# A change to a kernel

A Trainium2 kernel in raw Bass. Each change is traced through the code before it is run; then its result is given, and at the end why.

## The inputs

From the reference program:

~~~python
kernel_name = 'mk_macaron_d1_jaxref_r4_24a286'
~~~

The reference program's inputs, by name, type and shape:

~~~text
L0_attn_x: float32 [2, 2048, 256]
L0_attn_Wq: float32 [256, 256]
L0_attn_bq: float32 [256]
L0_attn_Wk: float32 [256, 256]
L0_attn_bk: float32 [256]
L0_attn_Wv: float32 [256, 256]
L0_attn_bv: float32 [256]
L0_attn_Wo: float32 [256, 256]
L0_attn_bo: float32 [256]
L0_ffn_gate_w: float32 [16, 256]
L0_ffn_Wg: float32 [16, 512, 256]
L0_ffn_Wu: float32 [16, 512, 256]
L0_ffn_Wd: float32 [16, 256, 512]
L0_ffn_Ws_g: float32 [512, 256]
L0_ffn_Ws_u: float32 [512, 256]
L0_ffn_Ws_d: float32 [256, 512]
~~~

## The kernel

This version passes the check below. Parts that the changes do not touch are left out, as marked.

~~~python
from contextlib import ExitStack
import numpy as np
B, S, D = 2, 2048, 256
N = B * S
P = 128
NT = N // P
TPB = S // P
NQ = NT // 4
E, F = 16, 512
CAP = S * 2 // E
H, HD = 16, 16
VW = HD + 1
DC = D // P
# ... lines 14 to 33 left out
class Signal:
# ... lines 35 to 39 left out
    def done(self, ins):
        self.part(ins, self.by)
    def bump(self, eng):
        eng.sem_inc(self.sem, self.by)
        self.total += self.by
    def at(self, n):
        return self.sem, self.base + int(n * self.by)
    def wait(self, eng, n):
        if n > 0:
            eng.wait_ge(*self.at(n))
class Steps:
    def __init__(self, sem, names):
        self.sem, self.names, self.K = sem, names, len(names)
        self.at = {n: k for k, n in enumerate(names)}
        assert len(self.at) == self.K
        self.next = 0
    def value(self, name, i, d=0):
        c = self.at[name] + 1 + d * self.K
        return i * self.K + c
    def wait(self, eng, name, i, d=0):
        v = self.value(name, i, d)
        if isinstance(v, int) and v <= 0:
            return
        eng.wait_ge(self.sem, v)
    def done(self, ins, name):
        assert self.names[self.next] == name, (self.names[self.next], name)
        self.next = (self.next + 1) % self.K
        ins.then_inc(self.sem, 1)
    def skip(self, eng, i, names):
        first = self.at[names[0]]
        v = i * self.K + first
        if v > 0:
            eng.wait_ge(self.sem, v)
# ... lines 73 to 75 left out
        eng.sem_inc(self.sem, len(names))
def passes(eng, n, body, tail=1):
# ... lines 78 to 86 left out
        self.bank = (0.0, 0.0)
        self.mode, self.S, self.V, self.P, self.free = None, 0, 0, 0, 0
        self.exps, self.scored, self.valued, self.masked = [], [], [], []
        self.ended, self.begin = {}, None
        self.before, self.step = None, None
    def occupy(self, k, until):
        self.bank = (until, self.bank[1]) if k == 0 else (self.bank[0], until)
    def then(self, *step):
        o = Order()
        o.pe, o.act, o.pool, o.bank = self.pe, self.act, self.pool, self.bank
        o.mode, o.S, o.V, o.P, o.free = self.mode, self.S, self.V, self.P, self.free
        o.exps, o.scored, o.valued, o.masked = list(self.exps), list(self.scored), list(self.valued), list(self.masked)
        o.ended = dict(self.ended)
        o.before, o.step = self, step
        return o
class Planner:
# ... lines 103 to 124 left out
        u, at = o.S, o.pe
# ... lines 126 to 135 left out
        n.S, n.mode = u + 1, "S"
        self.exponentials(n)
        return n
    def values(self, o):
        i = o.V
        if i >= self.NI or self.source[i] >= len(o.exps):
            return None
        at = max(o.pe, o.exps[self.source[i]] + self.FREED)
        if self.mask_of[i] is not None:
            if self.mask_of[i] >= len(o.masked):
                return None
            at = max(at, o.masked[self.mask_of[i]] + self.MASK_OUT)
        if i in self.first:
            at = max(at, o.bank[self.first[i] % 2])
        n = o.then("V", self.window(o))
        start = at if o.mode == "V" else max(at, o.pe + self.DRAIN)
        n.pe = start + 2 * (self.VALUES * self.share[i] + self.ROWS)
        n.valued.append(n.pe)
        n.V, n.mode = i + 1, "V"
        if i in self.final:
            n.occupy(self.final[i] % 2, n.pe + self.COPY)
            n.ended[self.final[i]] = self.window(o)
        self.exponentials(n)
        return n
# ... lines 160 to 170 left out
        n.pe, n.mode, n.P, n.free = max(o.pe + self.DRAIN, o.bank[j % 2]) + self.PIECE, "P", k + 1, w
# ... lines 172 to 177 left out
        for _ in range(self.ring):
# ... lines 179 to 223 left out
class Program:
# ... lines 225 to 237 left out
        self.shift = dram("shift", [B * H, 2, S])
# ... lines 239 to 243 left out
        at = self.nc.sbuf_base + -self.nc.sbuf_base % 32
# ... lines 245 to 248 left out
    def settle(self, eng):
        eng.sem_inc(self.settled, 1)
    def scope(self):
        st = ExitStack()
        nc = self.nc
        tag = f"{nc.next_id()}_"
        st.sb = lambda name, shape, dt=self.f32: st.enter_context(nc.sbuf_tensor(tag + name, shape, dt))
        st.ps = lambda name, shape, dt=self.f32: st.enter_context(nc.psum_tensor(tag + name, shape, dt))
        st.sem = lambda name: st.enter_context(nc.semaphore(tag + name))
        st.steps = lambda name, names: Steps(st.sem(name), names)
        return st
    def head_rows(self, a, b):
        return self.qk[a].rearrange("(b n h) s -> b n h s", b=B, h=H)[b]
    def load_stack(self, eng, dst, a, b, head, sem):
        tab, ds = self.head_rows(a, b), self.bass.ds
        for lo, n in ((0, 2 * HD), (2 * HD, HD)) if a == 0 else ((0, HD), (HD, 2 * HD)):
            eng.dma_start(dst[lo:lo + n, :].bitcast(self.f32), tab[0:n, ds(head - b * H, 1), :]).then_inc(sem, 16)
# ... lines 266 to 269 left out
    def load_constants(self, st):
# ... lines 271 to 273 left out
        self.ones = st.sb("ones", [P, P], self.bf16)
# ... lines 275 to 287 left out
        self.eps = st.sb("eps", [P, 1])
        self.token_of = st.sb("token_of", [P, TPB, E], self.f16)
        self.lead = st.sb("lead", [P, 2, 4])
        self.settled = st.sem("settled")
# ... lines 292 to 299 left out
        with self.scope() as t, nc.Block() as blk:
# ... lines 301 to 303 left out
            def _(sp):
                def load_x(q):
                    self.counter(f"x{q}", 16).done(sp.dma_start(self.first_x[:, q, :, :], self.ins["x"].rearrange("(q t p) d -> q p t d", t=4, p=P)[q]))
                load_x(0)
                sp.dma_start(self.ident[:, :], self.ins["c_ident"]).then_inc(s_id, 16)
                sp.dma_start(raw[:, :], self.ins["c_masks"]).then_inc(s_in, 16)
                sp.dma_start(self.bits[:, :], self.ins["c_bits"]).then_inc(s_in, 16)
                sp.dma_start(gate[:, :, :], self.ins["gate_wT"].rearrange("(c p) e -> p c e", p=P)).then_inc(s_gate, 16)
                sp.dma_start(route[:, :], self.ins["c_route"]).then_inc(s_id, 16)
                for q in range(1, EARLY):
                    load_x(q)
                sp.wait_ge(s_id, 32)
            @blk.vector
            def _(dve):
                dve.memset(self.ones32[:, :], 1.0)
                dve.memset(self.eps[:, :], EPS)
                dve.memset(self.gate[:, :, :].bitcast(self.f32), 0.0).then_inc(s_cast, 1)
                dve.wait_ge(s_in, 32)
                for k, m in enumerate((self.tri, self.ones)):
                    dve.tensor_copy(m[:, :], raw[:, k * P:(k + 1) * P])
                dve.tensor_copy(self.powers[:, :], self.bits[:, :])
                dve.wait_ge(s_gate, 16)
                dve.wait_ge(s_cast, 1)
                at = 3 * 2 * E
                dve.tensor_copy(self.gate[:, :, at:at + E], gate[:, :, :]).then_inc(s_cast, 1)
                dve.wait_ge(s_id, 32)
                dve.tensor_copy(self.same_expert[:, :], same_expert)
                for tt in range(TPB):
                    dve.tensor_scalar(self.token_of[:, tt, :], self.place.to_broadcast([P, E]), float(tt * P), None, ALU.add)
                dve.wait_ge(s_cast, 2)
                dve.tensor_tensor(self.gate[:, :, at + E:at + 2 * E], gate[:, :, :], self.gate[:, :, at:at + E].bitcast(self.f32),
                                  ALU.subtract).then_inc(s_cast, 1)
                dve.wait_ge(s_cast, 3)
    def ffn(self, x, out, first=0, ready=0, lead=False):
        nc, ALU, ACT, AX, bass = self.nc, self.ALU, self.ACT, self.AX, self.bass
        f32, f32r, bf16 = self.f32, self.f32r, self.bf16
        J, NI, W = NQ, NQ + E, 4 * P
        KN = 6
        with self.scope() as t, nc.Block() as blk:
# ... lines 343 to 366 left out
            std, rstd, shift = (t.sb(n_, [P, 2, 4]) for n_ in ("std", "rstd", "shift"))
# ... lines 368 to 372 left out
            pX, pC = t.ps("pX", [P, W]), t.ps("pC", [P, W])
# ... lines 374 to 405 left out
            s_LT, s_L, s_turned, s_T, s_G, s_U, s_D, s_tot, s_rpe = (sig("pe_" + n_) for n_ in
# ... lines 407 to 570 left out
            def _(sp):
# ... lines 572 to 618 left out
            def _(t_):
# ... lines 620 to 762 left out
            def _(a):
# ... lines 764 to 873 left out
            def _(v):
# ... lines 875 to 946 left out
                def low(s, f):
                    i = s - 1
                    v.wait_ge(*s_hh.at(4 * i + f + 1))
                    s_hl.done(v.tensor_tensor(hT[1][:, i % 2, f, :], hf[:, f % 2, :], hT[0][:, i % 2, f, :].bitcast(f32), ALU.subtract))
# ... lines 951 to 1016 left out
                for s in range(1, J + 1):
                    side(s, "b")
                    mul(s, 0)
                    if s == 1:
                        v.wait_ge(*s_turned.at(1))
# ... lines 1022 to 1103 left out
            def _(g):
# ... lines 1105 to 1172 left out
        for made in self.signals.values():
            made.base = made.total
    def projections(self, st, x):
# ... lines 1176 to 1184 stand in the diff
            xq = lambda q: xq_ring[:, q % 3 - 1, :, :] if q > 1 and q % 3 else self.lead_x[q % 3][:, :, :]
            xn = t.sb("xn", [P, 2, 4, D])
            st6, mv = t.sb("st6", [P, 2, 4, 6]), t.sb("mv", [P, 2, 4, 2])
            std, rstd, shift = (t.sb(n_, [P, 2, 4]) for n_ in ("std", "rstd", "shift"))
# ... lines 1189 to 1196 stand in the diff
            squares = t.sb("squares", [P, 6, W], bf16)
            norm, top = t.sb("norm", [P, J // 2]), t.sb("top", [P, 1])
            best, prod = t.sb("best", [1, 2]), t.sb("prod", [1, 1])
            zero, warm = self.sq_at("zero", [B * H, 512], f32), t.sb("warm", [1, 1])
            pX = t.ps("pX", [P, DC, W])
            pQ = t.ps("pQ", [P, 3, W])
            pV = t.ps("pV", [P, 2, 2, D])
            pN = t.ps("pN", [P, W])
# ... lines 1205 to 1209 left out
            s_T, s_Q, s_V, s_N, s_tt = (sig("proj_pe_" + n_) for n_ in ("T", "Q", "V", "N", "top"))
            s_std, s_xn, s_xh, s_sq, s_hi, s_ve = (sig("proj_act_" + n_) for n_ in ("std", "xn", "xh", "sq", "hi", "v"))
            s_set, s_st6, s_mv, s_rstd, s_shift, s_xl, s_turn, s_norm, s_top, s_flag = (
# ... lines 1213 to 1224 stand in the diff
                def store(n):
                    q, a_ = n // 2, n % 2
                    if n < POOL_LOW:
                        sp.wait_ge(*s_lo.at(n + 1))
                    else:
                        sp.wait_ge(*s_last.at(n - POOL_LOW + 1))
                    bb, cc = q // (J // B), q % (J // B)
                    dst = self.qk[a_].rearrange("(b n p) s -> b p n s", n=4, b=B)[bb]
                    from_ = both[:, n % KS, :, :, :].rearrange("p h u w -> p (h u) w").bitcast(f32)
                    self.s_rows[n % KS].done(sp.dma_start(dst[:, :, cc * W:(cc + 1) * W], from_))
                s_c.done(sp.dma_start(bias[:, :], self.ins["b_rows"]))
                for k in range(S // W):
                    if k == 1:
                        load(2)
                    part = slice(k * W, (k + 1) * W)
                    s_trig[min(k, 1)].done(sp.dma_start(trig[:, :, part], self.ins["c_rope"][:, :, part]))
                sp.wait_ge(*s_clear.at(1))
                s_zero.done(sp.dma_start(self.shift.rearrange("h c (k s) -> h (c k) s", s=512),
                                         zero[:, :].unsqueeze(1).to_broadcast([B * H, 2 * S // 512, 512])))
                load(3)
                for q in range(J):
                    if q + 4 < J:
                        load(q + 4)
                    for half_ in range(2):
                        store(2 * q + half_)
                        if (q, half_) in HEAD_AFTER:
                            hh = HEAD_AFTER.index((q, half_))
                            sp.wait_ge(*s_clear.at(3))
# ... lines 1253 to 1260 stand in the diff
                        s_xl.wait(t_, 2 * (q - 1) + c + 1)
                        for j in range(4):
                            m = t_.transpose(pX[:, c, j * P:(j + 1) * P], xn[:, q % 2, j, c * P:(c + 1) * P], self.ident[:, :])
                        s_T.done(m)
                def rows(n):
# ... lines 1266 to 1271 stand in the diff
                                          xT[0][:, q % 2, c, :], xT[1][:, q % 2, c, :], c == 0, c == DC - 1)
                    s_Q.done(m)
                def first_rows():
# ... lines 1275 to 1279 left out
                    for c in range(DC):
# ... lines 1281 to 1288 stand in the diff
                            for c in range(DC):
                                m = self.product3(t_, pV[:, r, j, :], xT[0][:, q % 2, c, tok], xT[1][:, q % 2, c, tok],
                                                  w[0][:, c, 2 * D:], w[1][:, c, 2 * D:], c == 0, c == DC - 1)
                        s_V.done(m)
                def norms(q):
                    t_.wait_ge(*s_sq.at(4 * (q + 1)))
                    s_norm.wait(t_, q // 2)
                    for a_ in range(2):
                        at = 64 * a_ + 32 * (q % 2)
                        for u in range(2):
                            m = t_.matmul(pN[at:at + 32, :], head_of[:, :], squares[:, (4 * q + 2 * a_ + u) % 6, :], start=u == 0, stop=u == 1)
                    s_N.done(m)
                for j in range(4):
                    t_.wait_ge(*(s_n0.at(j + 1) if j < 3 else s_xn.at(1)))
                    for c in range(DC):
                        m = t_.transpose(pX[:, c, j * P:(j + 1) * P], xn[:, 0, j, c * P:(c + 1) * P], self.ident[:, :])
# ... lines 1305 to 1307 left out
                for q in range(J):
# ... lines 1309 to 1315 left out
                    if q + 1 < J:
# ... lines 1317 to 1328 stand in the diff
                    s_std.done(a.activation(std[:, q % 2, :], mv[:, q % 2, :, 1], ACT.Sqrt, bias=self.eps[:, :]))
# ... lines 1330 to 1338 left out
                def columns(q):
                    s_V.wait(a, 2 * (q - 1))
                    for c in range(DC):
# ... lines 1342 to 1348 stand in the diff
                def high(n):
# ... lines 1350 to 1357 stand in the diff
                        for j in range(2):
                            m = a.activation(dst[:, j, :, 0:HD], pV[:, r, j, :].rearrange("p (h w) -> p h w", w=HD), ACT.Copy)
                        s_ve.done(m)
# ... lines 1361 to 1364 left out
                for q in range(J):
                    square(4 * q)
                    square(4 * q + 1)
                    if q >= 1:
                        high(2 * q - 1)
# ... lines 1370 to 1372 left out
                        columns(q + 1)
# ... lines 1374 to 1386 stand in the diff
                    else:
# ... lines 1388 to 1399 left out
                def scale(q):
# ... lines 1401 to 1404 left out
                    s_shift.done(v.scalar_tensor_tensor(shift[:, q % 2, :], mv[:, q % 2, :, 0], -1.0, rstd[:, q % 2, :],
                                                        ALU.mult, ALU.mult))
                def low_columns(q):
                    for c in range(DC):
                        v.wait_ge(*s_xh.at(2 * q + c + 1))
                        s_xl.done(v.tensor_tensor(xT[1][:, q % 2, c, :], pX[:, c, :], xT[0][:, q % 2, c, :].bitcast(f32), ALU.subtract))
                def rotate(n):
                    q, u, k = n // 4, n % 2, n // 2 % 3
                    v.wait_ge(*s_Q.at(n + 1))
# ... lines 1414 to 1420 stand in the diff
                                                   trig[:, cs, at:at + W], ALU.add, ALU.mult)
                    s_turn.done(m)
# ... lines 1423 to 1427 left out
                with nc.allow_low_precision(reason="zeros and ones"):
                    s_set.done(v.tensor_reduce(head_of[:, 0:H], self.ident[:, :].rearrange("p (w h) -> p h w", h=H), AX.X, ALU.add))
# ... lines 1430 to 1432 left out
                for q in range(J):
                    rotate(4 * q)
                    rotate(4 * q + 1)
                    if q + 2 < J:
                        statistics(q + 2)
# ... lines 1438 to 1445 stand in the diff
                    v.wait_ge(*s_hi.at(n + 1))
# ... lines 1447 to 1470 stand in the diff
                s_clear.done(g.memset(heads[:, :, :, HD:HD + 1], 1.0))
                g.wait_ge(*s_xn.at(2))
                s_clear.done(g.memset(self.sk[:, 0, :, :].bitcast(f32), 1.0))
                def turned(n):
                    k = n % 3
                    g.wait_ge(*s_turn.at(2 * (n + 1)))
                    g.tensor_tensor(turns[k][:, 0, :], turns[k][:, 0, :], turns[k][:, 2, :], ALU.subtract)
                    s_y.done(g.tensor_tensor(turns[k][:, 1, :], turns[k][:, 1, :], turns[k][:, 3, :], ALU.add))
                def low(n):
                    g.wait_ge(*s_hi.at(n + 1))
                    s_lo.done(g.tensor_tensor(half[1][:, n % KS, :, :], turns[n % 3][:, 0:2, :],
                                              half[0][:, n % KS, :, :].bitcast(f32), ALU.subtract))
                for n in range(2 * J - 1):
# ... lines 1484 to 1489 stand in the diff
        s_w.done(sp.dma_start(self.qkv_raw[:, :, 2 * D:], self.ins["WvT"].rearrange("(c p) f -> p c f", p=P)))
    def exact_shift(self):
# ... lines 1492 to 1498 stand in the diff
            ident = t.sb("ident", [P, P], self.bf16)
            mx = t.sb("mx", [P, TPB])
            halves = t.sb("halves", [TPB, 2, P], self.f32r)
# ... lines 1502 to 1506 left out
            pe_h = self.own.steps("pe_head", ["turned"])
# ... lines 1508 to 1513 stand in the diff
                eng.end_ifs()
            def heads(eng, body):
# ... lines 1516 to 1524 stand in the diff
                        self.s_ld[0][pair].wait(sp, 1)
                    def head(b, h):
                        sp.wait_ge(s_go, h + 1)
                        self.load_stack(sp, qa, 0, b, h, s_ld)
                        self.load_stack(sp, ka, 1, b, h, s_ld)
                        dve_h.wait(sp, "lo", h)
                        sp.dma_start(self.shift.rearrange("h c (t p) -> h t c p", p=P)[h],
                                     halves[:, :, :].bitcast(self.f32)).then_inc(s_st, 16)
                    heads(sp, head)
                    sp.wait_ge(s_st, 16 * B * H)
                    for h in range(4):
# ... lines 1536 to 1552 stand in the diff
                        v.wait_ge(s_ld, 64 * h + 64)
# ... lines 1554 to 1563 left out
                        dve_h.done(v.tensor_scalar(halves[:, 0, :], pM[:, 0:P], -1.0, None, ALU.mult), "hi")
                        dve_h.wait(v, "hi", h)
                        dve_h.done(v.scalar_tensor_tensor(halves[:, 1, :], pM[:, 0:P], -1.0,
                                                          halves[:, 0, :].bitcast(self.f32), ALU.mult, ALU.subtract), "lo")
                        v.wait_ge(s_st, 16 * h + 16)
# ... lines 1569 to 1576 stand in the diff
                    def head(b, h):
                        with t_.Fori(0, TPB) as q:
                            dve_t.wait(t_, "query", h * TPB + q)
                            for c in range(S // 512):
                                o = pS[:, c * 512:(c + 1) * 512]
                                t_.matmul(o, qc[:, :], ka[:, c * 512:(c + 1) * 512], start=True, stop=False)
                                m = t_.matmul(o, ident[:, :], mask[:, bass.ds(q * -P + (OFF + c * 512), 512)],
                                              start=False, stop=True)
                            pe_t.done(m, "scores")
# ... lines 1586 to 1592 stand in the diff
            for n in range(ROWS_RING):
                self.s_rows[n].wait(sp, self.stored(2 * NQ // B if g < 4 else 2 * NQ, n))
        head = g * 4 + hh
        for a_, dst in enumerate((self.sq, self.sk)):
            for lo, n in ((0, 2 * HD), (2 * HD, HD)) if a_ == 0 else ((0, HD), (HD, 2 * HD)):
                loaded.part(sp.dma_start(dst[base + lo:base + lo + n, k, pair, cols].bitcast(self.f32),
                                         self.head_rows(a_, head // H)[0:n, head % H, cols]), 16)
# ... lines 1600 to 1602 left out
        at = 64 * (hh % 2) + 3 * HD
        return self.sq[at:at + 2, g % 2, hh // 2, :].bitcast(self.f32)
    def load_shift(self, sp, g, hh):
        self.s_ld[g % 2][hh // 2].part(sp.dma_start(self.shift_rows(g, hh), self.shift[g * 4 + hh]), 16)
    def attention(self, x, out):
# ... lines 1608 to 1611 left out
        KR = 3 * HD + 2
# ... lines 1613 to 1619 stand in the diff
            tO, yq = t.sb("tO", [P, 512]), t.sb("yq", [P, 512])
# ... lines 1621 to 1624 left out
            var, half_var, root, square, shift = (t.sb(n_, [P, 4]) for n_ in ("var", "half_var", "root", "square", "shift"))
# ... lines 1626 to 1721 left out
                ("copy", "rs", "y", "yq", "free", "yT", "w", "xb"))
# ... lines 1723 to 1730 stand in the diff
                    sp.wait_ge(*s_free.at(place[m, 1, 1] + 1))
# ... lines 1732 to 1741 left out
                for n in range(ROWS_RING):
                    self.s_rows[n].wait(sp, self.stored(2 * NQ, n))
# ... lines 1744 to 1756 left out
                for w in range(NW):
# ... lines 1758 to 1763 left out
                    if w == ahead_at:
                        sp.wait_ge(*s_S.at(over[NG - 2] + 1))
                        for q in range(AHEAD):
# ... lines 1767 to 1774 stand in the diff
                    return sk[rows, g % 2, h, kt * P:(kt + 1) * P], sq[rows, g % 2, h, lo:(qb + 1) * 512]
                arrived = set()
                def here(j, h):
                    g = blocks[j][0]
                    if (g, h) not in arrived:
                        arrived.add((g, h))
                        self.s_ld[g % 2][h].wait(t_, g // 2 + 1)
                    if (g, blocks[j][1]) == (0, QB // 2) and "rest" not in arrived:
                        arrived.add("rest")
                        t_.wait_ge(*self.s_rest.at(1))
                def scores(u):
                    kind, a_, b_ = units[u]
                    s_exp.wait(t_, u - RING + 1)
                    to = pS[:, u % RING, :, :]
                    if kind == "pair":
                        j, kt = whole[a_ // 2]
                        here(j, a_ % 2)
                        for e in range(2):
                            key, query = operands(j, kt, a_ % 2, e, blocks[j][1] * 512)
                            m = t_.matmul(to[:, e, :], key, query, start=True, stop=True)
                    else:
                        j, kt = a_, 4 * blocks[a_][1]
                        parts = [(b_, 1, slice(0, 384)), (b_, 3, slice(384, 512))] if b_ < 2 else [(h, 2, slice(256 * h, 256 * h + 256)) for h in range(2)]
                        for h, c, cols in parts:
                            here(j, h)
                            for e in range(2):
                                key, query = operands(j, kt + c, h, e, blocks[j][1] * 512 + c * P)
                                m = t_.matmul(to[:, e, cols], key, query, start=True, stop=True)
                    s_S.done(m)
                def values(n):
                    j, what, s = items[n]
                    g, qb = blocks[j]
                    if what == "whole":
                        kt, off, wd = whole[s][1], 0, 512
                        t_.wait_ge(*s_exp.at(unit_of[2 * s + 1] + 1))
                        from_ = lambda e: pr[:, (4 * s + e) % (4 * NR), :]
# ... lines 1811 to 1818 stand in the diff
                        assert off == 0
                        s_copy.wait(t_, j - 1)
                        s_free.wait(t_, max([place[p] + 1 for p, i in piece_behind.items() if i % 2 == j % 2 and i < j], default=0))
                    for e in range(GH):
                        at = ((g % GB) * GH + e) * VW
                        m = t_.matmul(pO[e * 32:(e + 1) * 32, j % 2, off:off + wd], vres[:, (g // GB) * TPB + kt, at:at + 32],
                                      from_(e), start=n == first[j], stop=n == final[j])
                    s_O.done(m)
                def project(m_, c, r):
# ... lines 1828 to 1830 left out
                    if (m_, c, r) in late:
                        t_.wait_ge(*s_exp.at(NU))
                        to = at_end(m_, c, r)
                    else:
                        s_free.wait(t_, n_)
                        t_.wait_ge(*s_copy.at(piece_behind[m_, c, r] + 1))
                        to = pO[:, piece_behind[m_, c, r] % 2, :]
                    for q in range(2):
                        tok = slice((2 * r + q) * P, (2 * r + q + 1) * P)
# ... lines 1840 to 1845 stand in the diff
                for w in range(NW):
                    if w + RING < NU:
                        scores(w + RING)
                    while n < len(items) and slot[n] == w:
                        values(n)
                        n += 1
                    if w in piece_at:
                        project(*piece_at[w])
# ... lines 1854 to 1863 stand in the diff
                            s_O.wait(a, item_no[whole[s - NR][0], "whole", s - NR] + 1)
                        at = 2 * (a_ % (2 * NR))
                        to = pr[:, at:at + 2, :]
# ... lines 1867 to 1889 stand in the diff
# ... lines 1890 to 1892 left out
                def heads_of(j, part=slice(0, 16), again=0):
                    g, qb = blocks[j]
                    c = (g % GB) // 2
                    if j == 0:
                        for k in range(ROWS_RING):
                            self.s_rows[k].wait(v, self.stored(2 * NQ, k))
# ... lines 1899 to 1923 left out
                def add(m, c, r):
# ... lines 1925 to 1929 left out
                    from_ = at_end(m, c, r) if (m, c, r) in late else pO[:, piece_behind[m, c, r] % 2, :]
# ... lines 1931 to 1945 left out
                def inverse_root():
                    link(v.tensor_scalar(var[:, :], mv[:, :, 1], EPS, None, ALU.add))
                    link(v.tensor_scalar(half_var[:, :], var[:, :], -0.5, None, ALU.mult))
                    link(v.tensor_scalar(seed[:, :], var[:, :].bitcast(self.i32), 1, None, ALU.logical_shift_right))
                    link(v.tensor_scalar(root[:, :].bitcast(self.i32), seed[:, :], -1.0, float(0x5f3759df), ALU.mult, ALU.add))
                    for _ in range(4):
                        link(v.tensor_tensor(square[:, :], root[:, :], root[:, :], ALU.mult))
                        link(v.tensor_tensor(square[:, :], square[:, :], half_var[:, :], ALU.mult))
                        link(v.scalar_tensor_tensor(root[:, :], square[:, :], 1.5, root[:, :], ALU.add, ALU.mult))
                    link(v.scalar_tensor_tensor(shift[:, :], mv[:, :, 0], -1.0, root[:, :], ALU.mult, ALU.mult))
                def normalize(m):
                    s_out[m % 4].wait(v, m // 4 + 1)
# ... lines 1958 to 1963 stand in the diff
# ... lines 1964 to 1976 left out
                    if n in piece_at:
                        add(*piece_at[n])
# ... lines 1979 to 1988 left out
                for again in range(2):
                    heads_of(j, slice(8 * again, 8 * again + 8), again)
# ... lines 1991 to 1996 stand in the diff
            assert nc_at(self.nc) == self.stage_at
            self.sq_at, self.sk_at = (self.region(st, n_, 32 * 1024) for n_ in ("sq", "sk"))
# ... lines 1999 to 2001 left out
            self.vres = st.sb("vres", [P, NT, H * VW + 16])
            self.rows_at = self.region(st, "rows", 32 * 1024)
            assert nc_at(self.nc) == self.stage_at + XQ_AT + 32 * 1024
            self.unsafe = st.sb("unsafe", [1, 1], self.i32)
# ... lines 2006 to 2014 stand in the diff
        prog.own, prog.signals = st, {}
        prog.load_constants(st)
# ... lines 2017 to 2019 left out
def layout(inputs):
# ... lines 2021 to 2023 left out
    masks = np.concatenate([p[:, None] <= p[None, :], np.ones((P, P))], 1).astype(np.float32)
# ... lines 2025 to 2063 left out
~~~

## The check

Each version is built for the chip and then run in the instruction-level simulator with its race detector on. The run must end, and the outputs must be finite and agree with the reference within bounds. A version can fail by a data race, a semaphore race, a deadlock, NaN or inf, wrong values, a read of memory that it has not written, or a refusal by the build. The simulator fills memory that was never written with NaN and refuses most reads of bytes that still belong to an earlier tile.

## Change 1, to the kernel above

~~~diff
--- before.py
+++ after.py
@@ -1176,9 +1176,11 @@
         nc, ALU, ACT, bass, AX = self.nc, self.ALU, self.ACT, self.bass, self.AX
         f32, f32r, bf16, sig = self.f32, self.f32r, self.bf16, self.counter
         J, W, KS = NQ, 4 * P, ROWS_RING
-        with self.scope() as t, nc.Block() as blk:
+        with self.scope() as t:
             w = self.lead_w
             trig = t.sb("trig", [P, 2, S])
+            turn_pair = t.sb("turn_pair", [P, 2, 4, W])
+            turn_last = t.sb("turns", [P, 4, W])
             bias = t.sb("bias", [P, 4])
             head_of = t.sb("head_of", [P, 32], bf16)
             xq_ring = t.sb("xq", [P, 2, 4, D])
@@ -1189,8 +1191,6 @@
             rstd_of = lambda q: rstd[:, q % 2, :] if q else self.lead[:, 0, :]
             shift_of = lambda q: shift[:, q % 2, :] if q else self.lead[:, 1, :]
             xT = [self.sk_at(f"xT{h}", [P, 2, DC, W], f32r, (16 + 8 * h) * 1024) for h in range(2)]
-            turn_pair = t.sb("turn_pair", [P, 2, 4, W])
-            turn_last = t.sb("turns", [P, 4, W])
             turns = [turn_pair[:, 0, :, :], turn_pair[:, 1, :, :], turn_last[:, :, :]]
             both = self.rows_at("halves", [P, KS, 2, 2, W], f32r)
             half = [both[:, :, h, :, :] for h in range(2)]
@@ -1213,12 +1213,14 @@
                 sig("proj_dve_" + n_) for n_ in ("set", "stats", "mv", "rstd", "shift", "xl", "turn", "norm", "top", "flag"))
             s_y, s_lo = (sig("proj_pool_" + n_) for n_ in ("y", "lo"))
             s_last, s_last_y = sig("proj_dve_lo"), sig("proj_dve_y")
-            POOL_LOW = 2 * J - 3
+            POOL_LOW = 2 * J - 4
+            FILL = 24
             HEAD_AFTER = ((4, 0), (4, 1), (5, 0), (5, 1))
             s_clear = self.s_clear
+            self.s_flag, self.s_turned, self.s_squared, self.s_values, self.s_kept = s_flag, s_turn, s_sq, s_V, s_ve
+            self.s_low, self.s_last, self.POOL_LOW = s_lo, s_last, POOL_LOW
             xv = x.rearrange("(q t p) d -> q p t d", t=4, p=P)
-            @blk.sync
-            def _(sp):
+            def on_sync(sp):
                 def load(q):
                     s_xn.wait(sp, q - 2)
                     s_x[q % 3].done(sp.dma_start(xq(q), xv[q]))
@@ -1253,8 +1255,7 @@
                             sp.wait_ge(*s_zero.at(1))
                             self.load_head(sp, 0, hh, slice(0, S // 2), self.s_ld[0][hh // 2])
                             self.load_shift(sp, 0, hh)
-            @blk.tensor
-            def _(t_):
+            def on_tensor(t_):
                 def turn(q):
                     t_.wait_ge(*s_xn.at(q + 1))
                     for c in range(DC):
@@ -1266,6 +1267,7 @@
                     q, k = n // 4, n % 4
                     t_.wait_ge(*s_xl.at(2 * (q + 1)))
                     s_sq.wait(t_, n - 2)
+                    s_turn.wait(t_, n - 2)
                     for c in range(DC):
                         cols = slice(k * P, (k + 1) * P)
                         m = self.product3(t_, pQ[:, n % 3, :], w[0][:, c, cols], w[1][:, c, cols],
@@ -1281,8 +1283,8 @@
                         t_.wait_ge(*s_xl.at(c + 1))
                         m = t_.matmul(pQ[:, 0, :], w[0][:, c, cols], xT[1][:, 0, c, :], start=False, stop=c == DC - 1)
                     s_Q.done(m)
-                def values(q):
-                    for r in range(2):
+                def values(q, halves=range(2)):
+                    for r in halves:
                         s_ve.wait(t_, 2 * (q - 1) + r + 1)
                         for j in range(2):
                             tok = slice((2 * r + j) * P, (2 * r + j + 1) * P)
@@ -1317,12 +1319,16 @@
                         turn(q + 1)
                     rows(4 * q + 2)
                     rows(4 * q + 3)
-                    values(q)
+                    if q + 1 < J:
+                        values(q)
+                values(J - 1, (0,))
                 norms(J - 1)
+                values(J - 1, (1,))
                 t_.wait_ge(*s_top.at(1))
                 s_tt.done(t_.transpose(pN[0:1, 0:P], top[:, :], self.ident[:, :]))
-            @blk.scalar
-            def _(a):
+                for _ in range(FILL):
+                    t_.matmul(pX[:, 0, 0:P], self.ones[:, :], self.ones[:, :], start=True, stop=True)
+            def on_scalar(a):
                 def deviation(q):
                     a.wait_ge(*s_mv.at(q))
                     s_rstd.wait(a, q - 2)
@@ -1342,7 +1348,7 @@
                         a.wait_ge(*s_T.at(2 * q + c + 1))
                         s_xh.done(a.activation(xT[0][:, q % 2, c, :], pX[:, c, :], ACT.Copy))
                 def square(n):
-                    a.wait_ge(*s_turn.at(n + 1))
+                    a.wait_ge(*s_Q.at(n + 1))
                     s_N.wait(a, (n - 6) // 4 + 1)
                     a.wait_ge(*s_c.at(1))
                     s_sq.done(a.activation(squares[:, n % 6, :], pQ[:, n % 3, :], ACT.Square, bias=bias[:, n % 4:n % 4 + 1]))
@@ -1350,8 +1356,8 @@
                     a.wait_ge(*(s_y.at(n + 1) if n < 2 * J - 1 else s_last_y.at(1)))
                     self.s_rows[n % KS].wait(a, n // KS)
                     s_hi.done(a.activation(half[0][:, n % KS, :, :], turns[n % 3][:, 0:2, :], ACT.Copy))
-                def value(q):
-                    for r in range(2):
+                def value(q, halves=range(2)):
+                    for r in halves:
                         a.wait_ge(*s_V.at(2 * q + r + 1))
                         dst = self.vres[:, 4 * q + 2 * r:4 * q + 2 * r + 2, 0:H * VW].rearrange("p t (h w) -> p t h w", w=VW)
                         a.wait_ge(*s_clear.at(2))
@@ -1374,13 +1380,17 @@
                     if q + 2 < J:
                         normalize(q + 2)
                     square(4 * q + 2)
-                    high(2 * q)
+                    if q + 1 < J:
+                        high(2 * q)
                     square(4 * q + 3)
-                    value(q)
+                    if q + 1 < J:
+                        value(q)
+                high(2 * J - 2)
+                value(J - 1, (0,))
+                a.activation(warm[:, :], self.eps[0:1, :], ACT.Exp)
+                value(J - 1, (1,))
                 high(2 * J - 1)
-                a.activation(warm[:, :], self.eps[0:1, :], ACT.Exp)
-            @blk.vector
-            def _(v):
+            def on_vector(v):
                 def statistics(q):
                     if q == 1:
                         v.wait_ge(*s_x1.at(0))
@@ -1414,7 +1424,7 @@
                     v.wait_ge(*s_c.at(1))
                     if n < 4 * (S // W):
                         v.wait_ge(*(s_trig[1].at(S // W - 1) if q else s_trig[0].at(1)))
-                    s_lo.wait(v, n // 2 - 2)
+                    s_lo.wait(v, min(n // 2 - 2, POOL_LOW))
                     at = (q % (J // B)) * W
                     for to, cs in ((u, 0), (3 - u, 1)):
                         m = v.scalar_tensor_tensor(turns[k][:, to, :], pQ[:, n % 3, :], bias[:, n % 4:n % 4 + 1],
@@ -1438,8 +1448,9 @@
                         scale(q + 2)
                     if q + 1 < J:
                         low_columns(q + 1)
-                    rotate(4 * q + 2)
-                    rotate(4 * q + 3)
+                    if q + 1 < J:
+                        rotate(4 * q + 2)
+                        rotate(4 * q + 3)
                     if q % 2 == 0 and q >= 2:
                         largest(q - 1)
                 def low(n):
@@ -1447,24 +1458,25 @@
                     s_last.done(v.tensor_tensor(half[1][:, n % KS, :, :], turns[n % 3][:, 0:2, :],
                                                 half[0][:, n % KS, :, :].bitcast(f32), ALU.subtract))
                 k = (2 * J - 1) % 3
+                low(POOL_LOW)
+                v.wait_ge(*s_last.at(1))
+                rotate(4 * J - 2)
+                rotate(4 * J - 1)
                 s_turn.wait(v, 4 * J)
                 v.tensor_tensor(turns[k][:, 0, :], turns[k][:, 0, :], turns[k][:, 2, :], ALU.subtract)
-                s_last_y.done(v.tensor_tensor(turns[k][:, 1, :], turns[k][:, 1, :], turns[k][:, 3, :], ALU.add))
-                low(POOL_LOW)
                 largest(J - 1)
                 s_norm.wait(v, J // 2)
                 s_top.done(v.tensor_reduce(top[:, :], norm[:, :], AX.X, ALU.max))
-                low(POOL_LOW + 1)
+                s_last_y.done(v.tensor_tensor(turns[k][:, 1, :], turns[k][:, 1, :], turns[k][:, 3, :], ALU.add))
                 v.wait_ge(*s_tt.at(1))
                 s_flag.done(v.tensor_reduce(best[:, :], pN[0:1, 0:P].rearrange("p (a h) -> p a h", a=2), AX.X, ALU.max))
                 v.wait_ge(*s_flag.at(1))
                 s_flag.done(v.tensor_tensor(prod[:, :], best[:, 0:1], best[:, 1:2], ALU.mult))
                 v.wait_ge(*s_flag.at(2))
                 s_flag.done(v.tensor_scalar(self.unsafe[:, :], prod[:, :], SAFE_NORMS, None, ALU.is_gt))
-                low(POOL_LOW + 2)
-                v.wait_ge(*s_flag.at(3))
-            @blk.gpsimd
-            def _(g):
+                for n in range(POOL_LOW + 1, 2 * J):
+                    low(n)
+            def on_gpsimd(g):
                 s_clear.done(g.memset(zero[:, :], 0.0))
                 g.memset(self.vres[:, :, H * VW:], 0.0)
                 heads = self.vres[:, :, 0:H * VW].rearrange("p t (h w) -> p t h w", w=VW)
@@ -1484,6 +1496,7 @@
                     turned(n)
                     if 1 <= n <= POOL_LOW:
                         low(n - 1)
+        return {"sync": on_sync, "tensor": on_tensor, "scalar": on_scalar, "vector": on_vector, "gpsimd": on_gpsimd}
     def load_projection_weights(self, sp):
         s_w = self.counter("proj_w", 16)
         s_w.done(sp.dma_start(self.qkv_raw[:, :, 0:2 * D], self.ins["WqkT"].rearrange("(c p) f -> p c f", p=P)))
@@ -1492,7 +1505,7 @@
         nc, ALU, ACT, bass, AX = self.nc, self.ALU, self.ACT, self.bass, self.AX
         KR, NEG = 3 * HD, -1e30
         OFF = S - P
-        with self.scope() as t, nc.Block() as blk:
+        with self.scope() as t:
             qa, ka = t.sb("qa", [KR, S], self.f32r), t.sb("ka", [KR, S], self.f32r)
             qc = t.sb("qc", [KR, P], self.f32r)
             mask = t.sb("mask", [P, OFF + S], self.bf16)
@@ -1508,6 +1521,7 @@
             s_ld, s_st, s_go = self.own.sem("load"), self.own.sem("store"), self.own.sem("go")
             s_mask, s_ident, s_again = self.own.sem("mask"), self.own.sem("ident"), self.own.sem("again")
             def guarded(eng, body):
+                eng.wait_ge(*self.s_flag.at(3))
                 r = eng.value_load(self.unsafe[0:1, 0:1], min_val=0, max_val=1)
                 with eng.If(r > 0):
                     body(eng)
@@ -1516,9 +1530,10 @@
                 for b in range(B):
                     with eng.Fori(b * H, (b + 1) * H) as h:
                         body(b, h)
-            @blk.sync
-            def _(sp):
+            def on_sync(sp):
                 def run(sp):
+                    sp.wait_ge(*self.s_kept.at(2 * NQ))
+                    sp.wait_ge(*self.s_last.at(2 * NQ - self.POOL_LOW))
                     for n in range(ROWS_RING):
                         self.s_rows[n].wait(sp, self.stored(2 * NQ, n))
                     for pair in range(2):
@@ -1536,17 +1551,19 @@
                         sp.dma_start(self.shift_rows(0, h), self.shift[h]).then_inc(s_again, 16)
                     sp.wait_ge(s_again, 64)
                 guarded(sp, run)
-            @blk.gpsimd
-            def _(g):
+            def on_gpsimd(g):
                 def run(g):
+                    g.wait_ge(*self.s_last.at(2 * NQ - self.POOL_LOW))
+                    g.wait_ge(*self.s_kept.at(2 * NQ))
                     g.memset(mask[:, :], 0.0).then_inc(s_mask, 1)
                     g.wait_ge(s_mask, 1)
                     g.affine_select(out=mask[:, :], in_=mask[:, :], compare_op=ALU.is_ge, fill=NEG, base=OFF,
                                     pattern=[[-1, OFF + S]], channel_multiplier=1).then_inc(s_mask, 1)
                 guarded(g, run)
-            @blk.vector
-            def _(v):
+            def on_vector(v):
                 def run(v):
+                    v.wait_ge(*self.s_last.at(2 * NQ - self.POOL_LOW))
+                    v.wait_ge(*self.s_kept.at(2 * NQ))
                     v.tensor_copy(ident[:, :], self.ident[:, :]).then_inc(s_ident, 1)
                     v.sem_inc(s_go, 1)
                     def head(b, h):
@@ -1569,8 +1586,7 @@
                         v.sem_inc(s_go, 1)
                     heads(v, head)
                 guarded(v, run)
-            @blk.tensor
-            def _(t_):
+            def on_tensor(t_):
                 def run(t_):
                     t_.wait_ge(s_mask, 2)
                     t_.wait_ge(s_ident, 1)
@@ -1586,7 +1602,9 @@
                         dve_t.wait(t_, "max", h * TPB + (TPB - 1))
                         pe_h.done(t_.transpose(pM[:, 0:P], mx[:, :], self.ident[:, :]), "turned")
                     heads(t_, head)
+                    t_.wait_ge(s_again, 64)
                 guarded(t_, run)
+        return {"sync": on_sync, "tensor": on_tensor, "vector": on_vector, "gpsimd": on_gpsimd}
     def load_head(self, sp, g, hh, cols, loaded):
         k, pair, base = g % 2, hh // 2, 64 * (hh % 2)
         if hh == 0:
@@ -1613,7 +1631,7 @@
         GB = NG // B
         NR = 4
         RING = 3
-        with self.scope() as t, nc.Block() as blk:
+        with self.scope() as t:
             sq, sk, vres = self.sq, self.sk, self.vres
             pr = t.sb("pr", [P, 4 * NR, 512])
             prs = t.sb("prs", [P, 2, 6, 512])
@@ -1723,8 +1741,7 @@
             split_no = {mc: k for k, mc in enumerate(quads)}
             by_quad = by_quad_of
             mine_of = lambda m: acc[:, 4 * (m % QB):4 * (m % QB) + 4, :]
-            @blk.sync
-            def _(sp):
+            def on_sync(sp):
                 def residual(m):
                     s_xin[m % 4].done(sp.dma_start(mine_of(m), by_quad(x)[m]))
                 def store(m):
@@ -1767,8 +1784,7 @@
                             self.s_ahead.done(sp.dma_start(self.xn_ahead[:, q, :, :], table[q]))
                 for m in range(READY, 8):
                     store(m)
-            @blk.tensor
-            def _(t_):
+            def on_tensor(t_):
                 def operands(j, kt, h, e, lo):
                     g, qb = blocks[j]
                     rows = slice(64 * e, 64 * e + KR)
@@ -1811,8 +1827,8 @@
                     else:
                         kt, off, wd = 4 * qb + s, P * s, 512 - P * s
                         s_exp.wait(t_, source_of(j, s) + 1)
-                        from_ = lambda e: (prs[:, j % 2, e, 0:384], prs[:, j % 2, 4 + e % 2, 256 * (e // 2):256 * (e // 2) + 256],
-                                           prs[:, j % 2, e, 384:512])[s - 1]
+                        from_ = lambda e: (prs[:, (j + 1) % 2, e, 0:384], prs[:, (j + 1) % 2, 4 + e % 2, 256 * (e // 2):256 * (e // 2) + 256],
+                                           prs[:, (j + 1) % 2, e, 384:512])[s - 1]
                     if items[n] in mask_no:
                         t_.wait_ge(*s_mask.at(mask_no[items[n]] + 1))
                     if n == first[j]:
@@ -1840,6 +1856,9 @@
                         m = self.product3(t_, to[:, q * D:(q + 1) * D], yT[0][:, tok], yT[1][:, tok],
                                           wo[0][:, c, :], wo[1][:, c, :], True, True)
                     s_piece.done(m)
+                t_.wait_ge(*self.s_turned.at(4 * NQ))
+                t_.wait_ge(*self.s_squared.at(4 * NQ))
+                t_.wait_ge(*self.s_kept.at(2 * NQ))
                 for u in range(RING):
                     scores(u)
                 n = 0
@@ -1854,10 +1873,13 @@
                 assert n == len(items)
                 for piece in late:
                     project(*piece)
-            @blk.scalar
-            def _(a):
+            def on_scalar(a):
+                a.wait_ge(*self.s_turned.at(4 * NQ))
                 for u, (kind, a_, b_) in enumerate(units):
                     a.wait_ge(*s_S.at(u + 1))
+                    if (kind, a_) == ("pair", 4):
+                        a.wait_ge(*self.s_low.at(self.POOL_LOW))
+                        a.wait_ge(*self.s_last.at(2 * NQ - self.POOL_LOW))
                     if kind == "pair":
                         s = a_ // 2
                         if s >= NR:
@@ -1867,23 +1889,21 @@
                     else:
                         if a_ >= 2:
                             s_O.wait(a, max(item_no[a_ - 2, "cut", c] for c in ((1, 3), (1, 3), (2,))[b_]) + 1)
-                        to = prs[:, a_ % 2, 2 * b_:2 * b_ + 2, :]
+                        to = prs[:, (a_ + 1) % 2, 2 * b_:2 * b_ + 2, :]
                     s_exp.done(a.activation(to, pS[:, u % RING, :, :], ACT.Exp, scale=HD ** -0.5))
-            @blk.gpsimd
-            def _(g):
+            def on_gpsimd(g):
                 for u, j, what, s in masks:
                     g.wait_ge(*s_exp.at(u + 1))
                     self.settle(g)
                     if what == "whole":
                         blk_ = pr[:, (4 * s) % (4 * NR):(4 * s) % (4 * NR) + 4, 0:P]
                     elif s == 2:
-                        blk_ = prs[:, j % 2, 4:6, :].rearrange("p b (h w) -> p (b h) w", w=256)[:, :, 0:P]
+                        blk_ = prs[:, (j + 1) % 2, 4:6, :].rearrange("p b (h w) -> p (b h) w", w=256)[:, :, 0:P]
                     else:
-                        blk_ = prs[:, j % 2, 0:4, (0 if s == 1 else 384):(P if s == 1 else 512)]
+                        blk_ = prs[:, (j + 1) % 2, 0:4, (0 if s == 1 else 384):(P if s == 1 else 512)]
                     s_mask.done(g.affine_select(out=blk_, in_=blk_, compare_op=ALU.is_ge, fill=0.0, base=0,
                                                 pattern=[[0, GH], [1, P]], channel_multiplier=-1))
-            @blk.vector
-            def _(v):
+            def on_vector(v):
                 blocks_of = lambda a_: a_.rearrange("p (k d) -> p k d", d=2 * HD)
                 flat = lambda a_: a_.rearrange("p k d -> p (k d)")
                 def turn(j, part=slice(0, 512)):
@@ -1958,6 +1978,7 @@
                     for j in range(4):
                         i = v.tensor_scalar(mine_of(m)[:, j, :], mine_of(m)[:, j, :], root[:, j:j + 1], shift[:, j:j + 1], ALU.mult, ALU.add)
                     self.s_norm.done(i)
+                v.wait_ge(*self.s_values.at(2 * NQ))
                 s_ones.done(v.memset(sk[:, 1, :, :].bitcast(f32), 1.0))
                 for n in range(NW):
                     if n in stats_at:
@@ -1991,6 +2012,7 @@
                     split(*quads[-1], slice(256 * again, 256 * again + 256), again)
                 for piece in late:
                     add(*piece)
+        return {"sync": on_sync, "tensor": on_tensor, "scalar": on_scalar, "vector": on_vector, "gpsimd": on_gpsimd}
     def attn(self, x, out):
         sig = self.counter
         with self.scope() as st:
@@ -2006,9 +2028,32 @@
             self.s_rows = [sig(f"rows_stored{k}", 16) for k in range(ROWS_RING)]
             self.s_rest = sig("rest", 16 * 16)
             self.s_ld = [[sig(f"loaded{k}{pair}", 16 * 10) for pair in range(2)] for k in range(2)]
-            self.projections(st, x)
-            self.exact_shift()
-            self.attention(x, out)
+            project, shift, attend = self.projections(st, x), self.exact_shift(), self.attention(x, out)
+            with self.nc.Block() as blk:
+                @blk.sync
+                def _(sp):
+                    project["sync"](sp)
+                    shift["sync"](sp)
+                    attend["sync"](sp)
+                @blk.tensor
+                def _(t_):
+                    project["tensor"](t_)
+                    shift["tensor"](t_)
+                    attend["tensor"](t_)
+                @blk.scalar
+                def _(a):
+                    project["scalar"](a)
+                    attend["scalar"](a)
+                @blk.vector
+                def _(v):
+                    project["vector"](v)
+                    shift["vector"](v)
+                    attend["vector"](v)
+                @blk.gpsimd
+                def _(g):
+                    project["gpsimd"](g)
+                    shift["gpsimd"](g)
+                    attend["gpsimd"](g)
 def build(nc, ins, out):
     prog = Program(nc, ins, out)
     with prog.scope() as st:
~~~

### Trace

1. The hunks in order.
 - Projections: the per-engine block goes. `turn_pair` and `turn_last` move up behind `trig`.
 - `POOL_LOW` goes from 13 to 12 (J = 8), `FILL` = 24 appears, and counters are exported.
 - TensorE: `rows` gains `s_turn.wait(t_, n - 2)`, `values(7)` is cut in two around `norms(7)`, and 24 matmuls write `pX[:, 0, 0:P]`.
 - ScalarE: `square` waits on `s_Q` instead of `s_turn` (bank `pQ[:, n % 3, :]`). The tail is reordered.
 - VectorE: `rotate(30)` and `rotate(31)` move behind `low(12)`, and lows 13 to 15 go last.
 - Exact shift: the block goes, and waits on `s_flag`, `s_kept`, `s_last` and `s_again` are added.
 - Attention: the block goes, entry waits are added, and the `prs` parity is flipped.
 - `attn`: one block runs the three phases on each queue, except ScalarE's, which has no exact shift.

2. Low counts. Pool runs `low(n - 1)` for n = 1..12, which is lows 0..11, so `s_lo` reaches 12. VectorE runs `low(12)`, then `range(13, 16)`, so `s_last` reaches 4. `store(12)` waits for `s_last.at(1)` and `store(15)` for `s_last.at(4)`. `2 * NQ - self.POOL_LOW` is also 4. The counts agree.

3. Can the turn ring be overwritten early? Pair 14 reuses pair 11's slot, and `min(12, 12)` waits for Pool's `low(11)`. Pair 15 reuses pair 12's slot. Its wait clamps to 12, and `v.wait_ge(*s_last.at(1))` before `rotate(30)` covers `low(12)`. `low(12)` itself waits for `s_hi` 13, so ScalarE's read has ended too. Closed.

4. Does the tail deadlock?
 - `low(12)` needs `high(12)`, which ScalarE issues in q = 6 and which needs Pool's `turned(12)`, that is `s_turn` 26. Those rotates are earlier.
 - `rows(30)` needs `s_turn` 28 and `rows(31)` needs 29. `rotate(28)` precedes the deferred part.
 - `square(30)` and `square(31)` need `s_Q` 31 and 32 only. `high(14)` needs `turned(14)`, that is `s_turn` 30.
 - `norms(7)` needs `s_sq` 32. `values(7, (0,))` before it needs `s_ve` 13, from `value(6)`. The other half needs 14.
 - VectorE gets `s_N`, issues `s_top`, then `s_last_y`. TensorE answers with `s_tt`, and the flags reach 3. Then lows 13..15 find `s_hi` 14, 15 and 16. No cycle is visible.

5. Reuse of `pQ`. `rows(n)` writes the bank of n - 3. It needs square n - 3 and rotate n - 3, each a count of n - 2. Both waits are present, so the write is ordered after both reads. For n = 3 both waits ask for 1. Closed for writes.

6. Are the two readers of that bank still ordered? Before, `a.wait_ge(*s_turn.at(n + 1))` put `square(n)` behind `rotate(n)`. Now ScalarE has `a.wait_ge(*s_Q.at(n + 1))`, then `s_N.wait` and `s_c`. VectorE has `v.wait_ge(*s_Q.at(n + 1))`, then trig and `s_lo` waits.
 - n = 0: both are released by `s_Q` = 1 and read `pQ[:, 0, :]`, all 128 partitions, 512 fp32, one 2 KiB bank. `s_N.wait(a, (0 - 6) // 4 + 1)` has a non-positive count and does nothing.
 - n = 13: both read bank 13 % 3 = 1 after `s_Q` 14. `s_N` 2 and `s_lo` 4 order neither read against the other.
 - n = 31: both read bank 1 after `s_Q` 32. VectorE comes later through `low(12)`, but nothing orders it after the square.
 The Trainium skill's PSUM page says that ScalarE and VectorE on one bank and quadrant collide, reads against reads included, with wrong data for the readers. Different columns or addresses do not help. Nothing printed closes this.

7. PSUM across the removed barrier. TensorE enters attention after `s_turned` 32, `s_squared` 32 and `s_kept` 16, which cover the readers of `pQ` and `pV`. `pX` was last read by `low_columns(7)`, issued on VectorE before `rotate(28)`. `pN` is last read by the `best` reduction, covered by `eng.wait_ge(*self.s_flag.at(3))`. The 24 fill matmuls sit on TensorE's own queue, and matmuls complete in program order. Their operand `self.ones` is written in `load_constants`. Closed whichever banks `pS` and `pO` take.

8. SBUF under `pr` and `prs`. `pr` is 16 * 512 * 4 = 32 KiB, lying over `trig` (16 KiB) and `turn_pair` (16 KiB). Pairs 0..3 write only `trig`, whose readers are the rotates, covered by `s_turned` 32. Pair 4 first reaches `turn_pair` and waits for `s_low` 12 and `s_last` 4. `prs` half 1 starts at 44 KiB, over `xq` and `xn`, and the flipped parity gives it to block 0. `prs` half 0 covers `turn_last`, so block 1's cut must come after the pair 4 wait. The unit order is left out, so no finding is made there.

9. Other entries into attention.
 - VectorE's `memset(sk[:, 1, :, :])` lands on `xT` and follows `self.s_values.at(2 * NQ)`, so the last TensorE reads are done.
 - Sync passes `store(15)` first. It follows `s_last` 4, hence all VectorE flags and `s_hi` 16, hence all of ScalarE's projection. TensorE's projection work except the fills precedes `s_tt`. With sync's own `s_rows` waits right before them, which end the stores' reads of that ring, the residual loads are therefore safe.
 - Pool masks only after `s_exp`.
 - In the exact shift, the Pool and VectorE bodies have their own waits, TensorE waits for the mask and `ident`, and `s_again` 64 holds TensorE until the reloads land.

10. Does `s_last_y`, now several operations after the first `tensor_tensor`, still cover it? Both are on VectorE, a strict FIFO, and the increment is on the later one. `high(15)` waits for it. Closed.

11. Weighing. The counters, turn ring, deadlock candidates and removed barriers close on printed lines, except for the unseen unit order. The dropped `s_turn` wait in `square` leaves ScalarE and VectorE reading the same `pQ` bank with no order, from the first row group on. It is met first and repeats 32 times. Values could still agree if the check reports only pairs that include a write, and that is the main way to a pass. The forecast is a PSUM bank conflict, held with moderate confidence.

Verdict before the run: it fails with a data race (chance of passing: 45 in 100).

### Result

The version failed with a data race.

~~~text
PsumBankConflict: PSUM bank conflict (core 0): DVE READ(6618_pQ) and the earlier Activation READ(6618_pQ) both use PSUM bank 2, partitions 0-31, and nothing orders them: the earlier instruction is Activation instruction #349 and engine DVE is only synchronized with Activation instructions through #344.
Prior Instruction I-11824 : ACT Activation wait:S[49_proj_const]>=16 out=[dt.bfloat16@6618_squares_set:[[3072, 128], [1, 512]]] in=[dt.float32@6618_pQ_set:[[1536, 128], [1, 512]], dt.float32@6618_bias_set:[[4, 128], [1, 1]], 1, 0] func=ActivationFunctionType.Square  update:S[49_proj_act_sq]++1
Current Instruction I-13788 : DVE TensorScalarPtr wait:S[49_proj_trig_first]>=16 out=[dt.float32@6618_turn_pair_set:[[4096, 128], [1, 512]]] in=[dt.float32@6618_pQ_set:[[1536, 128], [1, 512]], dt.float32@6618_bias_set:[[4, 128], [1, 1]], dt.float32@6618_trig_set:[[4096, 128], [1, 512]]] op0=AluOpType.add reverse0=False op1=AluOpType.mult reverse1=False apply_transpose=False is_tensor_scalar_addr=False is_scalar_tensor_tensor=True is_tensor_tensor_scan=False negate_second_output=False 
~~~

## Trying a fix

Step 6 found this fault. The message's bank 2 is `pQ[:, 0, :]`: the ScalarE Square waits for `proj_const`, the VectorE read for `proj_trig_first`, and VectorE knows ScalarE only through #344, not #349. Restoring the `s_turn` wait in `square` orders all 32 pairs.

~~~diff
--- before.py
+++ after.py
@@ -1349,5 +1349,5 @@
                         s_xh.done(a.activation(xT[0][:, q % 2, c, :], pX[:, c, :], ACT.Copy))
                 def square(n):
-                    a.wait_ge(*s_Q.at(n + 1))
+                    a.wait_ge(*s_turn.at(n + 1))
                     s_N.wait(a, (n - 6) // 4 + 1)
                     a.wait_ge(*s_c.at(1))
~~~

Each `square(n)` again follows `rotate(n)`, and the waits in `rows` protect bank reuse. The new risk is a cycle through the deferred rotates: `square(30)` needs `rotate(30)`, which needs `low(12)` and hence `high(12)`, already issued by ScalarE in q = 6, so none appears. The merged phases, the left-out unit order and block 1's `prs` half over `turn_last` may still hide a second fault, which keeps the odds moderate. Chance of passing: 70 in 100.

The patched version passed the check.

The run confirms that the restored wait removes the conflict and that `square(30)` behind the deferred `rotate(30)` does not deadlock; the patched version was not run on a chip. The patch cures the fault. It gives up squares issued ahead of their rotates, including 30 and 31, which now also stand behind `low(12)`. For those two, `rotate` could wait for `s_sq.at(n + 1)` instead.

## Why change 1 failed

The rule comes from the message and agrees with the PSUM page of the Trainium skill: two engines may not access one bank and quadrant unordered, even when both only read. Before the change, `a.wait_ge(*s_turn.at(n + 1))` in `square` put ScalarE's read behind the read in `rotate(n)`. The new `s_turn.wait(t_, n - 2)` in `rows` orders only the later overwrite. A chip would be exposed to harm: that page gives `PSUM_COLLISION` for ScalarE-read against VectorE-read, with readers mostly getting wrong data.

The trace in hindsight. The forecast was right. Step 6 decided it, with the n = 0 case that likely matches the message, and its figures for n = 13 and n = 31 hold. Step 11's doubt, that the check might report only pairs that include a write, is settled: the message names two reads. Step 8 left the unit order open because those lines are left out, and made no finding. The patched version passes with the `POOL_LOW`, tail, `prs` parity and merged-block edits untouched, so in the simulator the closings of steps 2 to 5 and 7 to 10 met no objection. The bodies of the exact shift stand under `with eng.If(r > 0):`, and nothing printed shows that a run entered them, so the pass says little about that part of step 9. Step 4 is too short in one line: `square(30)` and `square(31)` need more than `s_Q` 31 and 32, since they also wait for `s_N` 7 and `s_c` 1. The patched version keeps both of those waits and ended, so the omission hid no deadlock there.

To carry over. When a change replaces a wait on another reader's counter with a wait on the producer's, check whether the old wait also kept ScalarE and VectorE apart on one PSUM bank, since two reads of a bank and quadrant need an order too.
